# A change to a kernel

A Trainium2 kernel in raw Bass. Each change is traced through the code before it is run; then its result is given, and at the end why.

## The inputs

From the reference program:

~~~python
kernel_name = 'mk_seq_preln_d2_jaxref_r8_d3afc8'
~~~

The reference program's inputs, by name, type and shape:

~~~text
L0_attn_x: float32 [8, 512, 128]
L0_attn_wq: float32 [128, 16, 64]
L0_attn_bq: float32 [16, 64]
L0_attn_wk: float32 [128, 16, 64]
L0_attn_bk: float32 [16, 64]
L0_attn_wv: float32 [128, 16, 64]
L0_attn_bv: float32 [16, 64]
L0_attn_wo: float32 [16, 64, 128]
L0_attn_bo: float32 [128]
L0_ffn_w_gate: float32 [352, 128]
L0_ffn_w_up: float32 [352, 128]
L0_ffn_w_down: float32 [128, 352]
L1_attn_Wq: float32 [128, 16, 8]
L1_attn_Wk: float32 [128, 16, 8]
L1_attn_Wv: float32 [128, 16, 8]
L1_attn_Wout: float32 [16, 8, 128]
L1_ffn_norm_w: float32 [128]
L1_ffn_w1: float32 [512, 128]
L1_ffn_w3: float32 [512, 128]
L1_ffn_w2: float32 [128, 512]
L1_ffn_gate_w: float32 [8, 128]
L1_ffn_a1: float32 [8, 16, 128]
L1_ffn_b1: float32 [8, 512, 16]
L1_ffn_a3: float32 [8, 16, 128]
L1_ffn_b3: float32 [8, 512, 16]
L1_ffn_a2: float32 [8, 16, 512]
L1_ffn_b2: float32 [8, 128, 16]
~~~

## The kernel

This version passes the check below. Parts that the changes do not touch are left out, as marked.

~~~python
from contextlib import ExitStack
import numpy as np
import concourse.bass as bass
from concourse import mybir
F32 = mybir.dt.float32
BF16 = mybir.dt.bfloat16
I32 = mybir.dt.int32
ALU = mybir.AluOpType
ACT = mybir.ActivationFunctionType
AX = mybir.AxisListType
P = 128
NB, S, D = 8, 512, 128
# ... lines 13 to 27 left out
class Steps:
    def __init__(self, eng, sem, i=0, per=0):
        self.eng, self.sem, self.base, self.n, self.per = eng, sem, (i * per if per else 0), 0, per
# ... lines 31 to 34 left out
    def wait(self, value=None):
        self.eng.wait_ge(self.sem, self.base + self.n if value is None else value)
# ... lines 37 to 41 left out
def wait_apart(eng, turns, sem, value):
    eng.wait_ge(sem, value)
    eng.sem_inc(turns, 1)
LAST = NB - 1
RING = 4
RING_BANKS = (1, 2, 3, 7)
def is_seq(i, b):
    return isinstance(i, int) and i == b
def wait_if(eng, sem, value):
    if not isinstance(value, int) or value > 0:
        eng.wait_ge(sem, value)
def in_pairs(eng, turn):
    turn(0, 0)
    with eng.Fori(0, (NB - 2) // 2) as j:
        turn(j * 2 + 1, 1)
        turn(j * 2 + 2, 0)
    turn(LAST, LAST % 2)
# ... lines 59 to 70 left out
def apply_norm(nc, g, dve, ch, src, dst, ready, skip=0, k=0):
    dve.wait_ge(g.factor_ready, ready)
    for t in range(NT):
        ch.step(nc.vector.tensor_scalar(dst(t), src(t)[:, skip:D], g.mv[:, k, t, 0:1], g.factor[:, k, t:t + 1], ALU.subtract, ALU.mult))
    ch.wait()
def norm_factor(nc, g, pool, ch, ready, rms=False, k=0):
    wait_apart(pool, g.turns_g, g.stats_ready, ready)
    ch.link(nc.gpsimd.tensor_scalar(g.vare[:], g.mv[:, k, :, 1], EPS_LN, 1.0, ALU.add, ALU.mult))
    if not rms:
        nc.gpsimd.tensor_tensor(g.factor[:, k, :], g.vare[:], g.mhalf[:], ALU.pow).then_inc(g.factor_ready, 1)
# ... lines 81 to 87 left out
    nc.gpsimd.tensor_tensor(g.factor[:, k, :], g.fac1[:], g.vare[:], ALU.mult).then_inc(g.factor_ready, 1)
# ... lines 89 to 110 left out
def attention0(nc, g, w):
    X, XN, xs, xT, PRE, ident = g.X, g.XN, g.xs, g.xT, g.PRE, g.ident
    with ExitStack() as ctx:
# ... lines 114 to 147 left out
        def _(sp):
            def load_x(b, loaded):
                sp.dma_start(X[:, NT * b:NT * (b + 1), :], w["x"][b].rearrange("(t p) d -> p t d", p=P)).then_inc(loaded, 16)
            def stage(i):
                wait_apart(sp, g.turns_s, normed, i + 1)
                wait_if(sp, g_ready, i)
                sp.dma_start(xs[:, :, :], XN[:, bass.ds(i * NT, NT), :]).then_inc(staged, 16)
# ... lines 155 to 157 left out
            for b in range(1, NB):
                load_x(b, x_loaded)
            stage(0)
# ... lines 161 to 163 left out
            with sp.Fori(0, NB - 1) as j:
                stage(j + 1)
        @block.tensor
        def _(pe):
            def turn_x(i):
                pe.wait_ge(staged, i * 16 + 16)
                wait_if(pe, xT_ready, i)
                for t in range(NT):
                    ins = nc.tensor.transpose(PS[:, 0, t * P:(t + 1) * P], xs[:, t, :], ident[:])
                ins.then_inc(turned, 1)
# ... lines 174 to 203 left out
            def turn(i, slot):
                for u in range(16):
                    k_or_q(i, u)
                    if u >= 10:
                        k_by_x(i, u - 10)
                for c in (6, 7):
                    k_by_x(i, c)
                if not is_seq(i, 0):
                    output(i - 1, 1 - slot, range(0, 6))
                if not is_seq(i, LAST):
                    turn_x(i + 1)
                if not is_seq(i, 0):
                    output(i - 1, 1 - slot, range(6, NC0))
            pe.wait_ge(w_loaded, 16 * len(loads))
            turn_x(0)
            pe.wait_ge(w_ready, 1)
            in_pairs(pe, turn)
            output(LAST, LAST % 2, range(NC0))
        @block.scalar
        def _(act):
            def keep_x(i):
                act.wait_ge(turned, i + 1)
                nc.scalar.activation(xT[:, :], PS[:, 0, :], ACT.Copy).then_inc(xT_ready, 1)
# ... lines 227 to 236 left out
            def turn(i, slot):
                for u in range(16):
                    act.wait_ge(kq_ready, i * 16 + u + 1)
                    wait_if(act, kq_done, i * 16 + u + 1 - RING)
                    nc.scalar.activation(E[:, u % RING, :], PS[:, RING_BANKS[u % RING], :], ACT.Exp, bias=m1[:, 0:1]).then_inc(e_ready, 1)
                    if u in after and not is_seq(i, 0):
                        part, c = steps[after.index(u)]
                        part(i - 1, 1 - slot, c)
                if not is_seq(i, LAST):
                    keep_x(i + 1)
            nc.scalar.preload_act_table_set("natural_log_exp_and_others")
            act.wait_ge(consts, 4)
            keep_x(0)
            in_pairs(act, turn)
# ... lines 251 to 253 left out
        def _(pool):
            def factor(i):
                ch = Steps(pool, g.pool_steps_a, i, 1)
                norm_factor(nc, g, pool, ch, i + 1)
                ch.end()
# ... lines 259 to 265 left out
            def turn(i, slot):
                if not is_seq(i, 0):
                    weigh(i - 1)
                    ratio(i - 1, 1 - slot, 0)
                    ratio(i - 1, 1 - slot, 2)
                if not is_seq(i, LAST):
                    wait_apart(pool, g.turns_g, g.factor_ready, i + 1)
                    factor(i + 1)
                if not is_seq(i, 0):
                    ratio(i - 1, 1 - slot, 4)
                    ratio(i - 1, 1 - slot, 6)
# ... lines 277 to 281 left out
            factor(0)
# ... lines 283 to 285 left out
            in_pairs(pool, turn)
# ... lines 287 to 290 left out
        def _(dve):
# ... lines 292 to 317 left out
            def turn(i, slot):
                for u in range(17):
# ... lines 320 to 331 left out
                    if u == 9 and not is_seq(i, LAST):
                        if is_seq(i, 0):
                            dve.wait_ge(x_loaded, 16 * (NB - 1))
# ... lines 335 to 340 left out
            nc.vector.memset(XN[:, 0:NB * NT, 0:1], 1.0).then_inc(dve_setup, 1)
# ... lines 342 to 355 left out
            in_pairs(dve, turn)
# ... lines 357 to 365 left out
class Projection:
    def __init__(self, nc, g, sb, sem):
# ... lines 368 to 374 left out
        (self.staged, self.turned, self.xT_ready, self.q_ready, self.k_ready, self.qf_ready, self.kf_ready, self.part1,
         self.part2, self.rem1, self.part3, self.parts_out, self.s_ready, self.max_ready) = (sem("p_" + n) for n in (
             "staged", "turned", "xT_ready", "q_ready", "k_ready", "qf_ready", "kf_ready", "part1", "part2", "rem1",
             "part3", "parts_out", "s_ready", "max_ready"))
        self.rows_in = [sem("p_rows_in%d" % h) for h in range(NHALF)]
    def stage(self, sp, n):
        if not is_seq(n, 0):
            wait_apart(sp, self.g.turns_s, self.turned, n)
        sp.dma_start(self.g.xs[:, :, :], self.g.XN[:, bass.ds(n * NT, NT), :]).then_inc(self.staged, 16)
    def parts_to_rows(self, sp, n, slot, m):
        sp.wait_ge(self.part3, n * 2 + m + 1)
        for par in range(2):
            own = slice(64 * par, 64 * par + 64)
            for t, k, p in ((0, 3, 0), (3, 2, 1), (5, 1, 2)):
                src = self.parts[own, 0, p, :].unsqueeze(1).broadcast_to([64, k, S]) if m == 0 else self.parts[own, 1, 0:k, :]
                sp.dma_start(self.qk_rows[slot, m, par, 8 * t:8 * (t + k), :].rearrange("(t e) (a s) -> (e a) t s", t=k, a=NPAIR),
                             src).then_inc(self.parts_out, 16)
# ... lines 392 to 399 stand in the diff
                src = self.qk_rows[slot, m, par].rearrange("r (a s) -> r a s", a=NPAIR)[:, heads, :]
                sp.dma_start(dst, src).then_inc(self.rows_in[h], 16)
    def turn_x(self, pe, i):
        pe.wait_ge(self.staged, i * 16 + 16)
        for t in range(NT):
            ins = self.nc.tensor.transpose(self.g.PS[:, 0, t * P:(t + 1) * P], self.g.xs[:, t, :], self.g.ident[:])
        ins.then_inc(self.turned, 1)
    def project(self, pe, i, slot, weight, done):
        pe.wait_ge(self.xT_ready, i + 1)
        self.nc.tensor.matmul(self.g.PS[:, 0, :], weight[:, :], self.xT[:, slot, :], start=True, stop=True).then_inc(done, 1)
    def keep_x(self, act, i, slot):
        act.wait_ge(self.turned, i + 1)
        self.nc.scalar.activation(self.xT[:, slot, :], self.g.PS[:, 0, :], ACT.Copy).then_inc(self.xT_ready, 1)
    def keep(self, act, i, m, done, kept):
        act.wait_ge(done, i + 1)
        wait_if(act, self.part3, i * 2)
        wait_if(act, self.parts_out, i * 192)
        self.nc.scalar.activation(self.qkf[:, m, :], self.g.PS[:, 0, :], ACT.Copy, scale=(DH ** -0.5 if m == 0 else 1.0)).then_inc(kept, 1)
        act.wait_ge(kept, i + 1)
        self.nc.scalar.activation(self.parts[:, m, 0, :], self.qkf[:, m, :], ACT.Copy).then_inc(self.part1, 1)
    def second_part(self, act, i, m):
        act.wait_ge(self.rem1, i * 2 + m + 1)
        self.nc.scalar.activation(self.parts[:, m, 1, :], self.rem[:, m, :], ACT.Copy).then_inc(self.part2, 1)
    def first_rest(self, pool, i, m):
        pool.wait_ge(self.part1, i * 2 + m + 1)
        self.nc.gpsimd.tensor_tensor(self.rem[:, m, :], self.qkf[:, m, :], self.parts[:, m, 0, :], ALU.subtract).then_inc(self.rem1, 1)
    def third_part(self, pool, i, m):
        pool.wait_ge(self.part2, i * 2 + m + 1)
        self.nc.gpsimd.tensor_tensor(self.parts[:, m, 2, :], self.rem[:, m, :], self.parts[:, m, 1, :], ALU.subtract).then_inc(self.part3, 1)
def ffn0(nc, g):
    X, XN, PRE, ident, PS, pr = g.X, g.XN, g.PRE, g.ident, g.PS, g.projection
    with ExitStack() as ctx:
# ... lines 432 to 440 left out
        q_x, q_h = Scratch(sb, "qx", NT * D), [Scratch(sb, "qh%d" % half, 2 * I0) for half in range(2)]
        gs = sb("gs", [P, S])
        shift = sb("shift", [P, 2, NT])
        (gelu_ready, staged, turned, att_added, xq_ready, xq_turned, xqT_ready, gate_ready, silu_ready, h_made, hq_ready,
         hq_turned, hqT_ready, down_ready, down_added, xq_steps, h_steps, final_steps, w_turned, w_kept,
         h_rounded, up_ready, rescale_steps, cleared, cleared2, fixed_out, xn_ready, x_rounded, tail_steps,
         out_normed) = (sem(n) for n in (
             "gelu_ready", "staged", "turned", "att_added", "xq_ready", "xq_turned", "xqT_ready", "gate_ready", "silu_ready",
             "h_made", "hq_ready", "hq_turned", "hqT_ready", "down_ready", "down_added", "xq_steps", "h_steps", "final_steps",
             "w_turned", "w_kept", "h_rounded", "up_ready", "rescale_steps", "cleared", "cleared2", "fixed_out",
             "xn_ready", "x_rounded", "tail_steps", "out_normed"))
# ... lines 452 to 459 stand in the diff
            def stage(i):
                if not is_seq(i, 0):
                    sp.wait_ge(turned, i)
                sp.dma_start(gs[:, :], PRE[:, seq(i)]).then_inc(staged, 16)
            sp.wait_ge(gelu_ready, 1)
            stage(0)
            sp.wait_ge(gelu_ready, 2)
            with sp.Fori(0, NB - 1) as j:
                stage(j + 1)
            sp.wait_ge(cleared, 5)
            for slot in range(2):
                for m in range(2):
# ... lines 472 to 486 stand in the diff
                pe.wait_ge(staged, i * 16 + 16)
                if not is_seq(i, 0):
                    pe.wait_ge(xqT_ready, i)
                for t in range(NT):
                    ins = nc.tensor.transpose(PS[:, 0, t * P:(t + 1) * P], gs[:, t * P:(t + 1) * P], ident[:])
                ins.then_inc(turned, 1)
            def turn_xq(i):
                pe.wait_ge(xq_ready, i + 1)
                for t in range(NT):
                    ins = nc.tensor.transpose(PS[:, 0, t * P:(t + 1) * P], xq[:, t, :], ident[:])
                ins.then_inc(xq_turned, 1)
            def gate_up(i, half):
                if half == 0:
                    pe.wait_ge(xqT_ready, i + 1)
# ... lines 501 to 507 left out
            def down(i, half):
                pe.wait_ge(hq_ready, i * 2 + half + 1)
                if not (half == 0 and is_seq(i, 0)):
                    pe.wait_ge(hqT_ready, (i * 2 + half) * 2)
                for j in range(2):
                    for r, (k0, kn) in enumerate(KT0):
                        ins = nc.tensor.transpose(PS[0:kn, 6 + j, r * P:(r + 1) * P], hh[:, half, j, k0:k0 + kn], ident[:])
                ins.then_inc(hq_turned, 1)
                pe.wait_ge(hqT_ready, (i * 2 + half) * 2 + 2)
                if half == 0 and not is_seq(i, 0):
                    pe.wait_ge(down_added, i)
                for j in range(2):
                    t = 2 * half + j
                    for r, (k0, kn) in enumerate(KT0):
                        ins = nc.tensor.matmul(PS[:, 1, t * P:(t + 1) * P], hqT[0:kn, j, r, :], g.wdT[0:kn, r, :], start=(r == 0), stop=(r == 2))
# ... lines 523 to 545 stand in the diff
            ins.then_inc(w_turned, 1)
            for r, (k0, kn) in enumerate(KT0):
                ins = nc.tensor.transpose(PS[0:kn, 4, r * P:(r + 1) * P], g.ffn_w[:, 6 + r, 0:kn], ident[:])
            ins.then_inc(w_turned, 1)
            turn_gelu(0)
            pe.wait_ge(w_kept, 4)
            turn_xq(0)
            turn_gelu(1)
            gate_up(0, 0)
            turn(0)
            with pe.Fori(0, NB - 3) as j:
                turn(j + 1)
            turn(LAST - 1)
            turn(LAST)
        @block.scalar
        def _(act):
            def keep_xq(i):
                act.wait_ge(xq_turned, i + 1)
                nc.scalar.activation(xqT[:, :], PS[:, 0, :], ACT.Copy).then_inc(xqT_ready, 1)
# ... lines 565 to 575 left out
            def normalise(i, n, k, dst):
                act.wait_ge(g.factor_ready, n + NB + 1)
                for t in range(NT):
                    ins = nc.scalar.activation(dst(t), tile_of(X, i, t), ACT.Identity, bias=shift[:, k, t:t + 1], scale=g.factor[:, k, t:t + 1])
                return ins
            def norm_x(i):
                if not is_seq(i, 0):
                    act.wait_ge(xq_turned, i)
                n = 0 if is_seq(i, 0) else 1 if is_seq(i, 1) else i * 2 - 2
                normalise(i, n, 0, lambda t: xq[:, t, :]).then_inc(xn_ready, 1)
            def norm_out(i):
                n = 2 * NB - 1 if is_seq(i, LAST) else 2 * NB - 2 if is_seq(i, LAST - 1) else i * 2 + 3
                normalise(i, n, 1, lambda t: tile_of(XN, i, t)).then_inc(out_normed, 1)
            def turn(i):
                first, last = is_seq(i, 0), is_seq(i, LAST)
# ... lines 591 to 611 stand in the diff
            act.wait_ge(w_turned, 2)
            nc.scalar.activation(g.wgT[:, :], PS[:, 2, 0:I0], ACT.Copy).then_inc(w_kept, 1)
            nc.scalar.activation(g.wuT[:, :], PS[:, 3, 0:I0], ACT.Copy).then_inc(w_kept, 1)
            nc.scalar.activation(g.wdT[:, 0:2, :], PS[:, 4, 0:2 * P].rearrange("p (r n) -> p r n", r=2), ACT.Copy).then_inc(w_kept, 1)
            nc.scalar.activation(g.wdT[0:96, 2, :], PS[0:96, 4, 2 * P:3 * P], ACT.Copy).then_inc(w_kept, 1)
            norm_x(0)
# ... lines 618 to 625 stand in the diff
            def factor(n, k):
                ch = Steps(pool, g.pool_steps_b, n, 3)
                wait_apart(pool, g.turns_g, g.factor_ready, n + NB)
                wait_apart(pool, g.turns_g, g.stats_ready, n + NB + 1)
                ch.link(nc.gpsimd.tensor_scalar(g.vare[:], g.mv[:, k, :, 1], EPS_LN, 1.0, ALU.add, ALU.mult))
                ch.link(nc.gpsimd.tensor_tensor(g.factor[:, k, :], g.vare[:], g.mhalf[:], ALU.pow))
                ch.step(nc.gpsimd.tensor_tensor(shift[:, k, :], g.mv[:, k, :, 0], g.factor[:, k, :], ALU.mult))
                wait_apart(pool, g.turns_g, ch.sem, ch.base + ch.n)
                nc.gpsimd.tensor_scalar(shift[:, k, :], shift[:, k, :], -1.0, 1.0, ALU.mult, ALU.mult).then_inc(g.factor_ready, 1)
                ch.end()
            def rescale_x(i):
                pool.wait_ge(x_rounded, i + 1)
# ... lines 638 to 645 left out
            nc.gpsimd.memset(XN[:, NB * NT:(NB + 1) * NT, :], 0.0).then_inc(cleared, 1)
# ... lines 647 to 649 left out
                nc.gpsimd.memset(g.VA[:, slot, :, :, :], 0.0).then_inc(cleared, 1)
            pool.wait_ge(cleared, 5)
            nc.gpsimd.memset(g.VA[:, :, :, :, DH:DH + 1], 1.0).then_inc(cleared2, 1)
            factor(0, 0)
            rescale_x(0)
            factor(1, 0)
            rescale_h(0, 0)
            rescale_x(1)
            rescale_h(0, 1)
            with pool.Fori(0, NB - 2) as j:
                factor(j * 2 + 2, 0)
                rescale_h(j + 1, 0)
# ... lines 662 to 675 stand in the diff
            def whole(i):
                return X[:, bass.ds(i * NT, NT), :].rearrange("p a d -> p (a d)")
            def add_att(i):
                dve.wait_ge(turned, i + 1)
                nc.vector.tensor_tensor(whole(i), whole(i), PS[:, 0, :], ALU.add).then_inc(att_added, 1)
                if not is_seq(i, 0):
                    wait_apart(dve, g.turns_v, xn_ready, i)
                wait_apart(dve, g.turns_v, att_added, i + 1)
                ch = Steps(dve, xq_steps, i, XQ_STEPS)
                statistics(nc, g, dve, ch, lambda t: tile_of(X, i, t), 0)
            def quantise_x(i):
# ... lines 687 to 706 left out
            def add_down(i):
                dve.wait_ge(down_ready, i * 2 + 2)
                nc.vector.tensor_tensor(whole(i), whole(i), PS[:, 1, :], ALU.add).then_inc(down_added, 1)
                if not is_seq(i, 0):
                    wait_apart(dve, g.turns_v, out_normed, i)
# ... lines 712 to 715 left out
            def turn(i):
                first, last = is_seq(i, 0), is_seq(i, LAST)
                if not last:
                    add_att(i + 1)
                make_h(i, 0)
                quantise_h(i, 0)
                if not last:
                    quantise_x(i + 1)
                if not first:
                    add_down(i - 1)
                make_h(i, 1)
                quantise_h(i, 1)
            add_att(0)
            quantise_x(0)
            turn(0)
            with dve.Fori(0, NB - 2) as j:
                turn(j + 1)
            turn(LAST)
# ... lines 734 to 737 left out
def in_periods(eng, period):
    period(0, 0)
    with eng.Fori(0, 2) as j:
        period(j * 2 + 1, 1)
        period(j * 2 + 2, 0)
    for i in range(NB - 3, NB):
        period(i, i % 2)
def ring(n, last=False):
    return (n if last else n + (n >= 14) + (n >= 34)) % 3
def attention1(nc, g):
    X, XN, xs, ident, PS = g.X, g.XN, g.xs, g.ident, g.PS
    with ExitStack() as ctx:
# ... lines 750 to 761 left out
        on = sb("on", [P, NT, H1, DH])
        rc = sb("rc", [P, NT, 4])
        pr, VA = g.projection, g.VA
        qS, kS, xT = pr.qS, pr.kS, pr.xT
        turned, xT_ready, q_ready, k_ready, qf_ready, kf_ready, rows_in, s_ready, max_ready = (
            pr.turned, pr.xT_ready, pr.q_ready, pr.k_ready, pr.qf_ready, pr.kf_ready, pr.rows_in, pr.s_ready, pr.max_ready)
        scm = nc.dram_tensor("max_rows", [NHALF, 2, 3, 4 * S], BF16, kind="Internal").ap()
        consts, v_done, v_ready, max_read, max_steps, m_parts, m_turned, m_row = (sem(n) for n in (
            "consts", "v_done", "v_ready", "max_read", "max_steps", "m_parts", "m_turned", "m_row"))
        m_out, m_in = ([sem(n + str(h)) for h in range(NHALF)] for n in ("m_out", "m_in"))
        (exp_ready, masked, pv_ready, ot_kept, ot_turned, rc_ready, o_normed, on_turned, onT_ready,
         att_ready, att_added, norm_steps) = (sem(n) for n in (
             "exp_ready", "masked", "pv_ready", "ot_kept", "ot_turned", "rc_ready", "o_normed",
             "on_turned", "onT_ready", "att_ready", "att_added", "norm_steps"))
# ... lines 776 to 780 left out
        def _(sp):
            def maxima(n, slot, h):
                sp.wait_ge(m_row, n * 2 + h + 1)
# ... lines 784 to 788 left out
            def period(i, slot):
                if not is_seq(i, LAST):
                    pr.rows(sp, i + 1, 1 - slot, 1)
                if ahead(i):
                    pr.stage(sp, i + 3)
                maxima(i, slot, 1)
                if not (is_seq(i, LAST) or is_seq(i, LAST - 1)):
                    pr.rows(sp, i + 2, slot, 0)
                if ahead(i):
                    sp.wait_ge(rows_in[1], i * 64 + 128)
                    pr.parts_to_rows(sp, i + 3, 1 - slot, 0)
                if not is_seq(i, LAST):
# ... lines 801 to 810 stand in the diff
            for m in range(2):
                pr.parts_to_rows(sp, 2, 0, m)
            in_periods(sp, period)
        @block.tensor
        def _(pe):
            def operands(slot, quad, j):
                own = slice(64 * (j % 2), 64 * (j % 2) + 51)
                return qS[own, slot, 2 * quad + j // 2, :], kS[own, slot, 2 * quad + j // 2, :]
            def wait_banks(i, n, first, last):
                before = [m for m in range(n) if ring(m, last) == ring(n, last)]
                if before:
# ... lines 822 to 834 left out
            def maxima(i, slot, quad, u, ring_pair):
                if u == 0 and quad % 2 == 0:
                    pe.wait_ge(rows_in[quad // 2], i * 64 + 64)
                for n in range(0, len(UNIT_MAX[u]), 2):
# ... lines 839 to 843 left out
                    for half in range(2):
                        for j, col, k in both:
                            rows, end = slice(64 * (j % 2), 64 * (j % 2) + 64), col + (k + 1) * P
                            ins = nc.tensor.matmul(PS[:, 1 + 2 * ring_pair + j % 2, end - P + 64 * half:end], halves[rows, half, :],
                                                   halves[rows, 2 + half, 64 * half:P], start=False, stop=(half == 1))
                ins.then_inc(max_ready, 1)
# ... lines 850 to 885 left out
            def project_v(i, slot):
                pe.wait_ge(xT_ready, i + 1)
                for t in range(NT):
                    ins = nc.tensor.matmul(PS[:, 0, t * P:(t + 1) * P], xT[:, slot, t * P:(t + 1) * P], g.wv1[:, :], start=True, stop=True)
                ins.then_inc(v_done, 1)
            def turn_maxima(i, h):
                pe.wait_ge(m_parts, i * 2 + h + 1)
                tgt = PS[0:24, 0, :].bitcast(BF16)
                for t in range(NT):
                    ins = nc.tensor.transpose(tgt[:, t * P:(t + 1) * P], mpart[:, h, t, :, :, :].rearrange("p r k a -> p (r k a)"), identb[:, :])
                ins.then_inc(m_turned, 1)
            def period(i, slot):
                first, last = is_seq(i, 0), is_seq(i, LAST)
                for step, (quad, u) in enumerate(STEPS):
                    n = step if last else 2 * step
                    wait_banks(i, n, first, last)
                    scores(i, slot, quad, u, ring(n, last))
                    if not last:
                        n += 1
                        wait_banks(i, n, first, last)
                        maxima(i + 1, 1 - slot, quad, u, ring(n))
                    if (quad, u) == (0, 1) and not first:
# ... lines 908 to 914 stand in the diff
                    elif (quad, u) == (0, 3) and not first:
                        pe.wait_ge(m_row, i * 2 + 2)
                        turn_ot(i - 1, 3)
                    elif (quad, u) == (0, 4) and not last:
                        if first:
                            pe.wait_ge(m_row, 2)
                        else:
                            pe.wait_ge(o_normed, i * 4)
                        project_v(i + 1, 1 - slot)
                    elif (quad, u) == (1, 0) and not first:
                        if not last:
                            pe.wait_ge(v_ready, i + 2)
                        turn_on(i - 1)
                    elif (quad, u) == (1, 2) and ahead(i):
# ... lines 929 to 932 left out
                        pr.turn_x(pe, i + 3)
# ... lines 934 to 939 left out
                    elif (quad, u) == (1, 4) and ahead(i):
                        pe.wait_ge(o_normed, i * 4 + 1)
                        pr.project(pe, i + 3, 1 - slot, g.wq1, q_ready)
                    elif (quad, u) == (2, 0) and not first:
                        if ahead(i):
                            pe.wait_ge(qf_ready, i + 4)
# ... lines 946 to 948 left out
                    elif (quad, u) == (2, 2) and not last:
                        if first:
                            pe.wait_ge(qf_ready, 4)
                        else:
                            pe.wait_ge(att_added, i)
                        turn_maxima(i + 1, 0)
                    elif (quad, u) == (2, 3):
                        if last:
                            pe.wait_ge(att_added, i)
                        else:
                            pe.wait_ge(m_row, i * 2 + 3)
                        turn_ot(i, 1)
                    elif (quad, u) == (2, 4) and ahead(i):
                        pe.wait_ge(o_normed, i * 4 + 2)
                        pr.project(pe, i + 3, 1 - slot, g.wk1, k_ready)
                    elif (quad, u) == (3, 3):
                        if ahead(i):
                            pe.wait_ge(kf_ready, i + 4)
                        else:
                            pe.wait_ge(o_normed, i * 4 + 2)
                        turn_ot(i, 2)
                    if quad > 0 and u == 1:
                        weighted_v(i, slot, quad - 1)
            pe.wait_ge(consts, 2)
            for n, (quad, u) in enumerate(STEPS):
                if n >= 3:
# ... lines 975 to 1000 stand in the diff
            turn_ot(LAST, 3)
            turn_on(LAST)
            project_out(LAST)
        @block.scalar
        def _(act):
            def keep_v(i, slot):
                act.wait_ge(v_done, i + 1)
                nc.scalar.activation(VA[:, slot, :, :, 0:DH], PS[:, 0, :].rearrange("p (t h e) -> p t h e", t=NT, e=DH), ACT.Copy).then_inc(v_ready, 1)
            def keep_maxima(i, h):
                act.wait_ge(m_turned, i * 2 + h + 1)
                wait_if(act, m_out[h], i * 16)
                nc.scalar.activation(mrow[:, h, :], PS[0:24, 0, :].bitcast(BF16)[:, 0:S], ACT.Copy).then_inc(m_row, 1)
# ... lines 1013 to 1019 left out
            def period(i, slot):
                first, last = is_seq(i, 0), is_seq(i, LAST)
                for step, (quad, u) in enumerate(STEPS):
# ... lines 1023 to 1029 left out
                    elif (quad, u) == (0, 2):
                        keep_maxima(i, 1)
# ... lines 1032 to 1035 left out
                    elif (quad, u) == (1, 2) and ahead(i):
                        pr.keep_x(act, i + 3, 1 - slot)
                    elif (quad, u) == (1, 4) and ahead(i):
                        pr.keep(act, i + 3, 0, q_ready, qf_ready)
                    elif (quad, u) == (2, 2) and not last:
                        keep_maxima(i + 1, 0)
                        if ahead(i):
                            pr.second_part(act, i + 3, 0)
                    elif (quad, u) == (2, 4) and ahead(i):
                        pr.keep(act, i + 3, 1, k_ready, kf_ready)
                    elif (quad, u) == (3, 2) and ahead(i):
                        pr.second_part(act, i + 3, 1)
# ... lines 1048 to 1065 stand in the diff
        @block.gpsimd
        def _(pool):
            def factor(i):
                ch = Steps(pool, g.pool_steps_c, i, 6)
                norm_factor(nc, g, pool, ch, i + 3 * NB + 1, rms=True)
                ch.end()
            def period(i, slot):
                first, last = is_seq(i, 0), is_seq(i, LAST)
                for step, (quad, u) in enumerate(STEPS):
                    wait_apart(pool, g.turns_g, exp_ready, i * 20 + step + 1)
                    banks = PT[:, quad % 2, u, :].rearrange("p (b n) -> p b n", b=4 if u == 4 else 2)
                    for c in ((0, 3 * P) if u in (2, 3) else (0,)):
                        v = banks[:, :, c:c + P]
                        nc.gpsimd.affine_select(out=v, in_=v, pattern=[[0, 4 if u == 4 else 2], [1, P]], compare_op=ALU.is_ge,
                                                fill=0.0, base=0, channel_multiplier=-1).then_inc(masked, 1)
                    if (quad, u) == (2, 0) and ahead(i):
                        pr.first_rest(pool, i + 3, 0)
                    elif (quad, u) == (2, 3) and ahead(i):
                        pr.third_part(pool, i + 3, 0)
                    elif (quad, u) == (3, 0) and ahead(i):
                        pr.first_rest(pool, i + 3, 1)
                    elif (quad, u) == (3, 3) and ahead(i):
# ... lines 1088 to 1098 stand in the diff
        def _(dve):
            def maxima(i, quad, u, ring_pair):
                dve.wait_ge(max_ready, i * 20 + 5 * quad + u + 1)
                b = 1 + 2 * ring_pair
                if u < 2:
                    ins = nc.vector.tensor_reduce(negm[:, 3, :, 2 * quad + u], PS[:, b:b + 2, :], AX.X, ALU.max, negate=True)
                elif u < 4:
                    pair = 2 * quad + u - 2
                    nc.vector.tensor_reduce(negm[:, 2, :, pair], PS[:, b:b + 2, 0:384], AX.X, ALU.max, negate=True)
                    ins = nc.vector.tensor_reduce(negm[:, 0, :, pair], PS[:, b:b + 2, 384:512], AX.X, ALU.max, negate=True)
                else:
                    ins = nc.vector.tensor_reduce(negm[:, 1, :, 2 * quad:2 * quad + 2],
# ... lines 1111 to 1130 left out
            def add(i):
                Xb = X[:, bass.ds(i * NT, NT), :].rearrange("p a d -> p (a d)")
                dve.wait_ge(att_ready, i + 1)
                nc.vector.tensor_tensor(Xb, Xb, PS[:, 0, :], ALU.add).then_inc(att_added, 1)
                wait_apart(dve, g.turns_v, att_added, i + 1)
                statistics(nc, g, dve, Steps(dve, norm_steps, i, 3 * NT), lambda t: tile_of(X, i, t))
            def apply(i):
                ch = Steps(dve, norm_steps, i, 3 * NT)
                ch.n = 2 * NT
                apply_norm(nc, g, dve, ch, lambda t: tile_of(X, i, t), lambda t: tile_of(XN, i, t), i + 3 * NB + 1)
# ... lines 1141 to 1166 left out
def ffn1(nc, g, out):
    X, XN, xs, ident, PS = g.X, g.XN, g.xs, g.ident, g.PS
    NS = 22
    with ExitStack() as ctx:
# ... lines 1171 to 1203 left out
        def _(sp):
            def stage(i):
                if not is_seq(i, 0):
                    sp.wait_ge(turned, i)
                sp.dma_start(xs[:, :, :], XN[:, bass.ds(i * NT, NT), :]).then_inc(staged, 16)
# ... lines 1209 to 1212 left out
            stage(0)
            stage(1)
            with sp.Fori(0, NB - 2) as j:
                stage(j + 2)
                store(j)
            store(NB - 2)
            store(LAST)
            sp.wait_ge(stored, 16 * NB)
        @block.tensor
        def _(pe):
            def turn_x(i):
                pe.wait_ge(staged, i * 16 + 16)
                wait_if(pe, cm_ready, i - 1)
                for t in range(NT):
                    ins = nc.tensor.transpose(PS[:, 0, t * P:(t + 1) * P], xs[:, t, :], ident[:])
                ins.then_inc(turned, 1)
# ... lines 1229 to 1287 left out
            def turn(i, slot):
                first, last = is_seq(i, 0), is_seq(i, LAST)
                for n in range(8):
                    hidden(i, slot, n)
                    if n == 0 and not last:
                        turn_x(i + 1)
                    elif n == 1:
                        if not first:
                            down(i - 1)
                        if not last:
                            logits(i + 1, 1 - slot)
                            low_rank(i + 1, 1 - slot)
                    elif n == 5 and not last:
                        turn_selection(i + 1)
                    elif n >= 6 and not last:
                        masks(i + 1, 2 * n - 12)
                        masks(i + 1, 2 * n - 11)
                down_low_rank(i)
            pe.wait_ge(setup, 5)
            turn_x(0)
# ... lines 1308 to 1313 left out
            in_pairs(pe, turn)
            down(LAST)
        @block.scalar
        def _(act):
            def keep_x(i, slot):
                act.wait_ge(turned, i + 1)
                nc.scalar.activation(xT[:, slot, :], PS[:, 0, :], ACT.Copy, scale=g.norm_w[:, 0:1]).then_inc(xT_ready, 1)
# ... lines 1321 to 1332 left out
            def turn(i, slot):
                first, last = is_seq(i, 0), is_seq(i, LAST)
                for n, (f, s) in enumerate(STEPS):
                    act.wait_ge(h_ready, i * 8 + n + 1)
                    wait_if(act, act_ready, i * 8 + n - 1)
                    nc.scalar.activation(sg[:, n % 2, :], PS[:, 4 + 2 * (f % 2), :], ACT.Silu).then_inc(silu_ready, 1)
                    if last:
                        continue
                    if n == 0:
                        keep_x(i + 1, 1 - slot)
                    elif n == 1:
                        keep_logits(i + 1)
                    elif n == 4:
                        second_weight(i + 1)
                    elif n == 5:
                        keep_selection(i + 1)
                    elif n >= 6:
                        keep_mask(i + 1, 1 - slot, 2 * n - 12)
                        keep_mask(i + 1, 1 - slot, 2 * n - 11)
            nc.scalar.preload_act_table_set("silu_and_others")
            act.wait_ge(setup, 5)
            keep_x(0, 0)
# ... lines 1355 to 1359 left out
            in_pairs(act, turn)
        @block.gpsimd
        def _(pool):
            def turn(i, slot):
                for n, (f, s) in enumerate(STEPS):
                    pool.wait_ge(act_ready, i * 8 + n + 1)
                    nc.gpsimd.tensor_tensor(acts[:, s, f, :], acts[:, s, f, :], M[:, slot, 2 + s, :], ALU.mult).then_inc(weighted, 1)
                    if s == 1:
                        pool.wait_ge(weighted, i * 8 + n + 1)
                        nc.gpsimd.tensor_tensor(asum[:, f, :], acts[:, 0, f, :], acts[:, 1, f, :], ALU.add).then_inc(asum_ready, 1)
            in_pairs(pool, turn)
        @block.vector
        def _(dve):
# ... lines 1373 to 1419 left out
            def turn(i, slot):
                first, last = is_seq(i, 0), is_seq(i, LAST)
                for n, (f, s) in enumerate(STEPS):
                    dve.wait_ge(silu_ready, i * 8 + n + 1)
                    nc.vector.tensor_tensor(acts[:, s, f, :], sg[:, n % 2, :], PS[:, 5 + 2 * (f % 2), :], ALU.mult).then_inc(act_ready, 1)
                    if n == 1 and not first:
                        add_out(i - 1)
                    elif n == 3 and not last:
                        rank_experts(i + 1)
                    elif n == 4 and not last:
                        select(i + 1)
                if not last:
                    mask_u(i + 1, 1 - slot)
                mask_c(i, slot)
# ... lines 1434 to 1440 left out
            in_pairs(dve, turn)
            add_out(LAST)
def build(nc, **w):
    with ExitStack() as ctx:
# ... lines 1445 to 1450 left out
        g.X = sb("X", [P, NB * NT, D])
        g.XN = sb("XN", [P, (NB + 1) * NT, D])
        g.xs = sb("xs", [P, NT, D])
        g.xT = sb("xT", [P, S])
        g.st, g.mv, g.factor = sb("st", [P, 2, NT, 6]), sb("mv", [P, 2, NT, 2]), sb("factor", [P, 2, NT])
        g.fac1, g.vare, g.mhalf = (sb(n, [P, NT]) for n in ("fac1", "vare", "mhalf"))
        g.ident = sb("ident", [P, P])
        g.PRE = sb("PRE", [P, NB * S])
# ... lines 1459 to 1462 left out
        g.wq1, g.wk1, g.wv1, g.wout1 = (sb(n, [P, P]) for n in ("wq1", "wk1", "wv1", "wout1"))
# ... lines 1464 to 1468 left out
        g.gwt, g.before = sb("gwt", [P, E1]), sb("before", [P, 64])
        g.spread_f = sb("spread_f", [22, 4, P])
        g.later_loads = [(d_[:], s_) for d_, s_ in (
            (g.wq1, w["wq1"]), (g.wk1, w["wk1"]), (g.wv1, w["wv1"]), (g.wout1, w["wout1"]), (g.halves_f, w["halves_h"]), (g.norm_w, w["norm_w"]),
# ... lines 1473 to 1491 left out
def layout(a):
# ... lines 1493 to 1506 left out
    f["wq1"], f["wk1"] = perm(g["L1_attn_Wq"]), perm(g["L1_attn_Wk"])
# ... lines 1508 to 1520 left out
    rows = np.arange(P) % 64
    f["halves_h"] = c(np.stack([f["ident_h"][rows], f["ident_h"][rows + 64], causal[rows], causal[rows + 64]], axis=1))
    e, o = np.arange(E1)[:, None], np.arange(E1)[None, :]
    f["rank_h"] = np.broadcast_to((o < e).astype(np.float32).reshape(1, 64), (P, 64)).copy()
    sp = np.zeros((22, 4, P), np.float32)
# ... lines 1526 to 1532 left out
_OUT = ("out_0_dram", (NB, S, D))
# ... lines 1534 to 1545 left out
~~~

## The check

Each version is built for the chip and then run in the instruction-level simulator with its race detector on. The run must end, and the outputs must be finite and agree with the reference within bounds. A version can fail by a data race, a semaphore race, a deadlock, NaN or inf, wrong values, a read of memory that it has not written, or a refusal by the build. The simulator fills memory that was never written with NaN and refuses most reads of bytes that still belong to an earlier tile.

## Change 1, to the kernel above

~~~diff
--- before.py
+++ after.py
@@ -392,8 +392,6 @@
     def rows(self, sp, n, slot, h):
         wait_apart(sp, self.g.turns_s, self.parts_out, n * 192 + 192)
         wait_if(sp, self.s_ready, (n - 2) * 20 + 10 * h + 10)
-        if is_seq(n, 1):
-            sp.wait_ge(self.max_ready, 10 * h + 1)
         for par in range(2):
             own, heads = slice(64 * par, 64 * par + 51), slice(4 * h, 4 * h + 4)
             for m, dst in enumerate((self.qS[own, slot, heads, :], self.kS[own, slot, heads, :])):
@@ -452,8 +450,9 @@
         block = ctx.enter_context(nc.Block())
         def turns(eng, turn):
             turn(0)
-            with eng.Fori(0, NB - 2) as j:
+            with eng.Fori(0, NB - 3) as j:
                 turn(j + 1)
+            turn(LAST - 1)
             turn(LAST)
         @block.sync
         def _(sp):
@@ -472,15 +471,18 @@
                     for par in range(2):
                         sp.dma_start(pr.qk_rows[slot, m, par, 48:51, :].rearrange("r (a s) -> r a s", a=NPAIR),
                                      pr.fixed[:, m, :].unsqueeze(1).broadcast_to([3, NPAIR, S])).then_inc(fixed_out, 16)
-            sp.wait_ge(out_normed, 1)
+            sp.wait_ge(out_normed, 2)
             pr.stage(sp, 0)
+            pr.stage(sp, 1)
             sp.wait_ge(fixed_out, 16 * 8)
             for m in range(2):
                 pr.parts_to_rows(sp, 0, 0, m)
             for h in range(NHALF):
                 pr.rows(sp, 0, 0, h)
-            sp.wait_ge(out_normed, 2)
-            pr.stage(sp, 1)
+            pr.stage(sp, 2)
+            for m in range(2):
+                pr.parts_to_rows(sp, 1, 1, m)
+            pr.rows(sp, 1, 1, 0)
         @block.tensor
         def _(pe):
             def turn_gelu(i):
@@ -523,23 +525,32 @@
                 ins.then_inc(down_ready, 1)
             def turn(i):
                 gate_up(i, 1)
+                if is_seq(i, LAST - 1):
+                    pe.wait_ge(att_added, NB)
+                    pr.turn_x(pe, 0)
+                elif is_seq(i, LAST):
+                    pe.wait_ge(xqT_ready, NB)
+                    pr.project(pe, 0, 0, g.wk1, pr.k_ready)
                 if not is_seq(i, 0):
                     down(i - 1, 1)
-                if is_seq(i, LAST):
-                    pe.wait_ge(xqT_ready, NB)
-                    pr.turn_x(pe, 0)
+                if is_seq(i, LAST - 1):
+                    pr.project(pe, 0, 0, g.wq1, pr.q_ready)
+                elif is_seq(i, LAST):
+                    pe.wait_ge(pr.kf_ready, 1)
+                    pr.turn_x(pe, 1)
                 down(i, 0)
-                if is_seq(i, LAST):
-                    pr.project(pe, 0, 0, g.wq1, pr.q_ready)
-                    pe.wait_ge(pr.qf_ready, 1)
-                    pr.project(pe, 0, 0, g.wk1, pr.k_ready)
                 if not is_seq(i, LAST):
+                    if is_seq(i, LAST - 1):
+                        pe.wait_ge(pr.qf_ready, 1)
                     turn_xq(i + 1)
                     if not is_seq(i, LAST - 1):
                         turn_gelu(i + 2)
                     gate_up(i + 1, 0)
                 else:
+                    pr.project(pe, 1, 1, g.wq1, pr.q_ready)
                     down(i, 1)
+                    pe.wait_ge(pr.qf_ready, 2)
+                    pr.project(pe, 1, 1, g.wk1, pr.k_ready)
             for m in range(2):
                 for r, (k0, kn) in enumerate(KT0):
                     ins = nc.tensor.transpose(PS[:, 2 + m, k0:k0 + kn], g.ffn_w[0:kn, 3 * m + r, :], ident[0:kn, 0:kn])
@@ -591,21 +602,30 @@
                 if not last:
                     norm_x(i + 1)
                 silu(i, 1)
+                if is_seq(i, LAST - 1):
+                    pr.keep_x(act, 0, 0)
+                elif last:
+                    pr.keep(act, 0, 1, pr.k_ready, pr.kf_ready)
                 if not first:
                     keep_h(i - 1, 1)
-                if last:
-                    pr.keep_x(act, 0, 0)
+                if is_seq(i, LAST - 1):
+                    pr.keep(act, 0, 0, pr.q_ready, pr.qf_ready)
+                elif last:
+                    pr.keep_x(act, 1, 1)
+                    pr.second_part(act, 0, 0)
                 keep_h(i, 0)
-                if last:
-                    pr.keep(act, 0, 0, pr.q_ready, pr.qf_ready)
-                    pr.keep(act, 0, 1, pr.k_ready, pr.kf_ready)
-                else:
+                if not last:
                     keep_xq(i + 1)
                     silu(i + 1, 0)
                 if not first:
                     norm_out(i - 1)
                 if last:
+                    pr.second_part(act, 0, 1)
                     keep_h(i, 1)
+                    pr.keep(act, 1, 0, pr.q_ready, pr.qf_ready)
+                    pr.keep(act, 1, 1, pr.k_ready, pr.kf_ready)
+                    for m in range(2):
+                        pr.second_part(act, 1, m)
             for part in (slice(0, S), slice(S, NB * S)):
                 nc.scalar.activation(PRE[:, part], PRE[:, part], ACT.Gelu_apprx_tanh, bias=g.bo_c[:, 0:1]).then_inc(gelu_ready, 1)
             nc.scalar.preload_act_table_set("silu_and_others")
@@ -618,8 +638,6 @@
             keep_xq(0)
             silu(0, 0)
             turns(act, turn)
-            for m in range(2):
-                pr.second_part(act, 0, m)
             norm_out(LAST)
         @block.gpsimd
         def _(pool):
@@ -662,14 +680,18 @@
                 rescale_x(j + 2)
                 factor(j * 2 + 3, 1)
                 rescale_h(j + 1, 1)
+            pr.first_rest(pool, 0, 0)
             rescale_h(LAST, 0)
+            pr.first_rest(pool, 0, 1)
+            pr.third_part(pool, 0, 0)
             factor(2 * NB - 2, 1)
             rescale_h(LAST, 1)
+            pr.third_part(pool, 0, 1)
+            factor(2 * NB - 1, 1)
             for m in range(2):
-                pr.first_rest(pool, 0, m)
+                pr.first_rest(pool, 1, m)
             for m in range(2):
-                pr.third_part(pool, 0, m)
-            factor(2 * NB - 1, 1)
+                pr.third_part(pool, 1, m)
             pool.wait_ge(cleared2, 1)
         @block.vector
         def _(dve):
@@ -801,10 +823,6 @@
                     maxima(i + 1, 1 - slot, 0)
                 if ahead(i):
                     pr.parts_to_rows(sp, i + 3, 1 - slot, 1)
-            for m in range(2):
-                pr.parts_to_rows(sp, 1, 1, m)
-            pr.stage(sp, 2)
-            pr.rows(sp, 1, 1, 0)
             maxima(0, 0, 0)
             for h in range(NHALF):
                 sp.wait_ge(rows_in[h], 64)
@@ -908,7 +926,7 @@
                         weighted_v(i - 1, 1 - slot, 3)
                     elif (quad, u) == (0, 2):
                         if first:
-                            pe.wait_ge(kf_ready, 3)
+                            pe.wait_ge(m_row, 1)
                         else:
                             pe.wait_ge(o_normed, i * 4 - 1)
                         turn_maxima(i, 1)
@@ -975,26 +993,18 @@
                     pe.wait_ge(max_read, n - 2)
                 maxima(0, 0, quad, u, n % 3)
                 if n == 0:
-                    pr.turn_x(pe, 1)
-                elif n == 1:
-                    pr.project(pe, 1, 1, g.wq1, q_ready)
+                    project_v(0, 0)
                 elif n == 2:
-                    pe.wait_ge(qf_ready, 2)
-                    pr.project(pe, 1, 1, g.wk1, k_ready)
-                elif n == 8:
-                    pe.wait_ge(kf_ready, 2)
-                    project_v(0, 0)
-                elif n == 11:
                     pe.wait_ge(v_ready, 1)
-                    turn_maxima(0, 0)
-                elif n == 13:
-                    pe.wait_ge(m_row, 1)
                     pr.turn_x(pe, 2)
-                elif n == 15:
+                elif n == 4:
                     pr.project(pe, 2, 0, g.wq1, q_ready)
-                elif n == 17:
+                elif n == 6:
                     pe.wait_ge(qf_ready, 3)
                     pr.project(pe, 2, 0, g.wk1, k_ready)
+                elif n == 11:
+                    pe.wait_ge(kf_ready, 3)
+                    turn_maxima(0, 0)
             in_periods(pe, period)
             weighted_v(LAST, LAST % 2, 3)
             pe.wait_ge(o_normed, LAST * 4 + 3)
@@ -1048,18 +1058,13 @@
                     if quad > 0 and u == 1:
                         keep_ot(i, quad - 1)
             nc.scalar.preload_act_table_set("exp_and_others")
-            pr.keep_x(act, 1, 1)
-            pr.keep(act, 1, 0, q_ready, qf_ready)
-            pr.keep(act, 1, 1, k_ready, kf_ready)
-            for m in range(2):
-                pr.second_part(act, 1, m)
             keep_v(0, 0)
-            keep_maxima(0, 0)
             pr.keep_x(act, 2, 0)
             pr.keep(act, 2, 0, q_ready, qf_ready)
             pr.keep(act, 2, 1, k_ready, kf_ready)
             for m in range(2):
                 pr.second_part(act, 2, m)
+            keep_maxima(0, 0)
             in_periods(act, period)
             keep_ot(LAST, 3)
             keep_on(LAST)
@@ -1088,11 +1093,10 @@
                         pr.third_part(pool, i + 3, 1)
                     if (quad, u) == (2, 4) and not first:
                         factor(i - 1)
-            for n in (1, 2):
-                for m in range(2):
-                    pr.first_rest(pool, n, m)
-                for m in range(2):
-                    pr.third_part(pool, n, m)
+            for m in range(2):
+                pr.first_rest(pool, 2, m)
+            for m in range(2):
+                pr.third_part(pool, 2, m)
             in_periods(pool, period)
             factor(LAST)
         @block.vector
~~~

### Trace

1. Hunks in order.
 - `rows`: loses `if is_seq(n, 1): sp.wait_ge(self.max_ready, 10 * h + 1)`; touches `rows_in[h]`, `max_ready`.
 - `turns`: peels `turn(LAST - 1)`.
 - ffn0 sync: `out_normed` 2 at once; stages 0, 1, 2; `parts_to_rows(1)` and `rows(1, 1, 0)` moved in.
 - ffn0 PE: projections of sequences 0 and 1 in turns 6 and 7, PSUM bank 0.
 - ffn0 ACT: matching `keep_x`, `keep`, `second_part`.
 - ffn0 Pool: `first_rest`/`third_part` of 0 interleaved, of 1 added.
 - attention1 sync: the block for sequences 1 and 2 removed.
 - attention1 PE: (0,2) waits `m_row` 1; preamble steps renumbered.
 - attention1 ACT and Pool: sequence 1 work removed, `keep_maxima(0, 0)` moved behind sequence 2.

2. `turns`: 0, then 1..5 from the loop of NB-3 = 5 trips, then 6, 7. Eight turns, each once. The DVE keeps its own loop of 6. The count is right.

3. `stage(2)` reads XN tiles of sequence 2, but SP waits only `out_normed` 2. Is `norm_out(2)` ordered before it? `stage(2)` waits `turned` 2, from `turn_x(pe, 1)` in turn 7. PE earlier waited `att_added` 8, which the DVE raises in turn 6, after `add_down(4)` in turn 5 waited `out_normed` 4. So the tiles are written. xs is free because `turned` 2 covers the transposes of sequence 1.

4. Bank 0 in ffn0. Turn 6: `att_added` 8 means the last gelu transposes are consumed; `gate_up(6, 0)` already waited `xqT_ready` 7. `turn_x(0)` writes; `project` waits `xT_ready` 1; `turn_xq(7)` waits `qf_ready` 1. Turn 7: `xqT_ready` 8, then k of 0; `kf_ready` 1, then `turn_x(1)`; q of 1 waits `xT_ready` 2; k of 1 waits `qf_ready` 2. Each writer follows the reader it replaces.

5. Is there a cycle in turns 6 and 7?
 - Pool `first_rest(0, 0)` needs `part1` 1, from ACT `keep(0, 0)` in turn 6: present.
 - `first_rest(0, 1)` needs `part1` 2, after `silu(7, 1)` in turn 7. PE issues k of 0 before `down(6, 1)`, while ACT does `keep` before `keep_h(6, 1)`: orders agree.
 - `third_part(0, 0)` needs `second_part(0, 0)`, whose `rem1` 1 is already raised.
 - ACT `norm_out(6)` needs `factor(14, 1)`, whose statistics follow `add_down(6)`, which needs only `down(6, 1)`.
 - `keep(1, 0)` waits `part3` 2 and `parts_out` 192. SP sends those after Pool's `third_part(0, 1)`, behind `rescale_h(7, 1)`. PE issues `down(7, 1)` before its wait on `qf_ready` 2, so that work can finish.
 - `factor(15, 1)` precedes `first_rest(1, m)` and needs `down(7, 1)`. No cycle is visible.

6. Buffers of sequence 1: `keep(1, m)` overwrites qkf and parts[.., 0] after `part3` 2 and `parts_out` 192, so the Pool readers and the DMA readers of 0 are done. `first_rest(1, 0)` overwrites rem after `third_part(0, 0)`: it waits `part1` 3, which `keep(1, 0)` raises after its wait for `part3` 2. These are covered. Where wq1 and wk1 are loaded is left out, so that place stays unjudged.

7. attention1 PE: `project_v(0, 0)` at n = 0 writes bank 0. ACT already read k of 1 in ffn0, since `project_v` stands in the later block; the block's exit code is not printed, though bank 0 passes between blocks in this way elsewhere too. n = 2 waits `v_ready` 1 before `turn_x(2)`, which also frees xT slot 0 for `keep_x(2, 0)`. n = 6 waits `qf_ready` 3, n = 11 waits `kf_ready` 3, (0,2) waits `m_row` 1. ACT's order v, x, q, k, maxima matches PE's.

8. Now `rows_in[0]`. `rows(0, 0, 0)` starts four DMAs (2 par × 2 m), 4 × 16 = 64. `rows(1, 1, 0)` starts four more, up to 128. PE `maxima(0, 0, ...)` waits `rows_in[0]` ≥ 0·64 + 64 = 64 and then reads qS and kS slot 0. Which increments can meet 64? Before the change, `rows(1, 1, 0)` first waited `max_ready` 1, raised by PE after that wait, so only the first four DMAs could meet it.

9. After the change, SP between the two calls waits on:
 - `turned` 2 in `stage(2)`;
 - `part3` 3 and 4;
 - `parts_out` 384;
 - nothing from `wait_if`, whose value is (1-2)·20+10 = -10.
 None of them descends from `rows_in[0]`. `parts_out` 384 proves the parts DMAs landed, and it counts none of the increments of `rows_in[0]`. The Trainium skill's DMA page says completion is not FIFO per issuing engine, and that two DMAs in flight on one semaphore can fill each other's count. So three DMAs of `rows(0, 0, 0)` (48) and one of `rows(1, 1, 0)` (16) also make a count of 64.

10. Could another line close it? The first later wait of SP on `rows_in[0]` is `sp.wait_ge(rows_in[h], 64)` in attention1, after `maxima(0, 0, 0)`; both sets are issued by then. That wait also guards `parts_to_rows(2, 0, m)` overwriting qk_rows slot 0, and the mixed increments can meet it too. An engine barrier at the end of ffn0 would not by itself wait for DMAs; the code states its own DMA waits, such as `sp.wait_ge(stored, 16 * NB)`. Only a block exit that drains DMA queues would hide this, and that is unseen.

11. For h = 1, `rows(1, 1, 1)` is in period 0, after `maxima(0, 0, 0)` waited `m_row` 1. That comes from `turn_maxima(0, 0)` at n = 11, if twenty steps run five per quad, after PE's wait on `rows_in[1]` 64 at n = 10. That half of the removed wait is implied elsewhere; the h = 0 half is not.

12. Weighing: data flow, bank 0 and the progress of the queues hold. The fault is on `rows_in[0]`: a wait for 64 that the increments of two unordered sets of DMAs can meet. In simulated time the first set probably lands long before, so values should be right and the run should end; the detector is expected to report the semaphore. A data race on qS/kS slot 0 ranks behind it. Forecast: a semaphore race.

Verdict before the run: it fails with a semaphore race (chance of passing: 20 in 100).

### Result

The version failed with a semaphore race.

~~~text
SemaphoreRace: PE (I-3319) waits for semaphore $152 p_rows_in0 >= 64, which can be met by SP (I-1850) (incremented it to 16), SP (I-1851) (incremented it to 32), SP (I-1852) (incremented it to 48), SP (I-1853) (incremented it to 64) and also by SP (I-1879) (incremented it to 80), SP (I-1880) (incremented it to 96), SP (I-1881) (incremented it to 112), SP (I-1882) (incremented it to 128): on hardware the wait may pass after either.
~~~

## Trying a fix

Steps 8 and 9 found this: PE I-3319 is the wait for 64 in `maxima(0, 0, ...)`; SP I-1850 to I-1853 are the DMAs of `rows(0, 0, 0)`, and I-1879 to I-1882 those of `rows(1, 1, 0)`. SP must count the first 64 before issuing the second set.

~~~diff
--- before.py
+++ after.py
@@ -483,4 +483,5 @@
             for m in range(2):
                 pr.parts_to_rows(sp, 1, 1, m)
+            sp.wait_ge(pr.rows_in[0], 64)
             pr.rows(sp, 1, 1, 0)
         @block.tensor
~~~

The second set's increments are now ordered after the four that PE's wait counts. The added wait can finish: its four DMAs are already issued and depend on no later SP instruction. `rows(1, 1, 1)` already follows SP's wait for 64 on `rows_in[1]` in attention1. No space is added. The remaining risk is a fault in the moved projections that the first message hid; the printed orders suggest none. Chance of passing: 88 in 100.

The patched version passed the check.

The run confirms that the patched version passes with `rows(1, 1, 0)` kept in ffn0; it was not run on a chip. The patch cures the fault: the wait stands directly before the second set and counts the first four DMAs. It gives up at most the overlap of those two sets of DMAs. `rows(1, 1, 1)` already follows the same kind of wait in attention1, so no other printed place needs it.

## Why change 1 failed

The rule is that two DMAs in flight on one semaphore can fill each other's count, as the Trainium skill's DMA page says. An increment that a wait for at least a count does not count is safe when it is ordered after that wait or after the increments which the wait counted. Before the change the wait on `max_ready` gave the first order; the patch gives the second.

On a chip this was not run; the first set is issued much earlier, and before the second set SP waits for `parts_out` 384, raised by DMAs that it issued in between.

The trace in hindsight. Steps 8 and 9 decided it, and their point about the count holds. Step 5 is loose where it says that SP sends `part3` and `parts_out`: Pool's `third_part` raises `part3`, and of the two SP's DMAs raise only `parts_out`. It is also wrong that `add_down(6)` needs only `down(6, 1)`: it waits for `out_normed` 6 too, which ACT raises with `norm_out(5)` in its turn 6, so no cycle follows. The result settles step 10's doubt whether a block's exit hides the sharing: the checker still objects. Steps 7 and 10 leaned on unseen block exit code, and step 6 left the loads of `wq1` and `wk1` unjudged; the patched version keeps the moved projections and passes. On step 12's data race on slot 0: the message reports only the semaphore race, and the patched version has neither.

To carry over. When DMAs are issued earlier or a wait before them is dropped, check for every semaphore they raise that the new issue is ordered after the consumer's previous wait on it, or after the increments which that wait counts; waits on other semaphores do not count unless they follow from one of these.
